# A change to a kernel

A Trainium2 kernel in raw Bass. Each change is traced through the code before it is run; then its result is given, and at the end why.

## The inputs

The reference program's inputs, by name, type and shape:

~~~text
L0_attn_a_x: float32 [8, 512, 128]
L0_attn_a_W_K: float32 [16, 64, 128]
L0_attn_a_W_Q: float32 [16, 64, 128]
L0_attn_a_W_V: float32 [16, 64, 128]
L0_attn_a_W_O: float32 [128, 1024]
L0_attn_b_attn_norm_w: float32 [128]
L0_attn_b_Wq: float32 [128, 1024]
L0_attn_b_Wk: float32 [128, 1024]
L0_attn_b_Wv: float32 [128, 1024]
L0_attn_b_Wo: float32 [1024, 128]
L0_attn_b_attn_out_norm_w: float32 [128]
L0_attn_b_mlp_norm_w: float32 [128]
L0_attn_b_Wgate: float32 [128, 512]
L0_attn_b_Wup: float32 [128, 512]
L0_attn_b_Wdown: float32 [512, 128]
L0_ffn_gamma: float32 [128]
L0_ffn_beta: float32 [128]
L0_ffn_Wr: float32 [128, 8]
L0_ffn_br: float32 [8]
L0_ffn_W1: float32 [8, 128, 512]
L0_ffn_b1: float32 [8, 512]
L0_ffn_W2: float32 [8, 512, 128]
L0_ffn_b2: float32 [8, 128]
~~~

## The kernel

This version passes the check below. Parts that the changes do not touch are left out, as marked.

~~~python
import concourse.bass as bass
from concourse import mybir
from contextlib import ExitStack, contextmanager
f32 = mybir.dt.float32
bf16 = mybir.dt.bfloat16
f32r = mybir.dt.float32r
u32 = mybir.dt.uint32
i32 = mybir.dt.int32
ALU = mybir.AluOpType
ACT = mybir.ActivationFunctionType
AX = mybir.AxisListType
P = 128
B, T, D = 8, 512, 128
NT = T // P
EPS = 1e-5
START = 8
MASKED = -1e10
HUGE = 3e38
HA, DHA = 16, 64
ND = HA * NT
HB, DB = 8, 128
# ... lines 22 to 30 left out
def build_hybrid(nc, x, W_K, W_Q, W_V, W_O, attn_norm_w, Wq, Wk, Wv, Wo, out_norm_w, mlp_norm_w,
                 Wgate, Wup, Wdown, gamma, beta, Wr, br, W1, b1, W2, b2, out):
    root = ExitStack()
    with root:
        def sb(name, shape, dt=f32, at=root):
            return at.enter_context(nc.sbuf_tensor(name, shape, dt))
        def sem(name, at=root):
            if at is root:
                return at.enter_context(nc.semaphore(name))
            handle = nc.alloc_semaphore(name=name)
            at.semaphores.append(handle)
            return handle
# ... lines 43 to 49 left out
        bank = [root.enter_context(nc.psum_tensor(f"bank{k}", [P, 512], f32)) for k in range(8)]
        x_sb = sb("x_sb", [P, (B + 1) * NT, D])
        z_sb = sb("z_sb", [P, (B + 1) * NT, D])
# ... lines 53 to 79 left out
        ident = sb("ident", [P, P])
        mask = sb("mask", [P, T])
# ... lines 82 to 89 left out
        yg = nc.dram_tensor("expert_out", (TOP * B * T + BLK, D), f32, kind="Internal").ap()
        s_x0, s_xload = sem("s_x0"), sem("s_xload")
        Wq_sb, Wk_sb = z_sb[:, 0:HB, :], z_sb[:, HB:2 * HB, :]
        Wv_sb = z_sb[:, 3 * HB:4 * HB, :].rearrange("p h v -> p (h v)")
# ... lines 94 to 96 left out
        s_big = sem("s_big")
        head_weights = root.enter_context(ExitStack())
        def by_pair(weights):
            return weights.rearrange("p h (t e) -> p (h t) e", e=P)
# ... lines 101 to 107 stand in the diff
            def __init__(self, at, raw):
                self.raw = raw
                self.rows = z_sb[0:E * FC + 5, 2 * HB + NT, :]
                self.zero = z_sb[:, 2 * HB + NT + 1, :]
# ... lines 112 to 114 left out
                self.prod, self.evac, self.low = sem("s_prod", at), sem("s_evac", at), sem("s_low", at)
# ... lines 116 to 134 left out
            def pool(self, pool):
# ... lines 136 to 140 left out
                nc.gpsimd.memset(mask[:, 0:T - P], 0.0).then_inc(self.const, 1)
# ... lines 142 to 153 left out
                nc.gpsimd.memset(z_sb[:, B * NT:, :], 0.0).then_inc(self.const, 1)
# ... lines 155 to 164 left out
                nc.gpsimd.iota(fill[:, :, D], pattern=[[P, BT]], base=(TOP - 1) * B * T, channel_multiplier=1,
# ... lines 166 to 178 left out
            def turn(self, pe, job):
                w, k = divmod(job, 2)
                pe.wait_ge(self.heads[w], 16)
                if job >= 6:
                    pe.wait_ge(self.evac, job - 1)
                    pe.wait_ge(self.low, job - 1)
                for m in range(4):
                    c = 4 * k + m
                    mm = nc.tensor.transpose(bank[self.BANKS[job]][:, m * P:(m + 1) * P],
                                             self.raw[w][:, c * P:(c + 1) * P], ident[:, :])
                mm.then_inc(self.prod, 1)
# ... lines 190 to 207 stand in the diff
                    out=lo[:, four, :], in0=bank[self.BANKS[job]][:, :].rearrange("p (h e) -> p h e", e=D),
                    scalar=DHA ** -0.5 if w == 0 else 1.0, in1=hi[:, four, :], op0=ALU.mult,
                    op1=ALU.subtract).then_inc(self.low, 1)
            def dve_cols(self, dve):
# ... lines 212 to 215 left out
        class Ahead:
            def __init__(self, name, at, kind, src, scale, bias, want_sum=False, want_htok=False,
# ... lines 218 to 225 left out
                if whole:
                    self.xnT = sb(name + "_xnT", [P, 2, T], at=at)
                if split:
                    self.hi = sb(name + "_xnT_hi", [P, 2, T], f32r, at=at)
                    self.lo = sb(name + "_xnT_lo", [P, 2, T], f32r, at=at)
# ... lines 231 to 243 left out
                self.tr = sem(name + "_transposed", at)
# ... lines 245 to 247 left out
            def tiles(self, b, where=None):
# ... lines 249 to 301 left out
            def dve_y_to(self, dve, b, u, where):
                for t in range(NT):
                    nc.vector.tensor_scalar(where[:, bass.ds(b * NT + t, 1), :], self.src[:, bass.ds(b * NT + t, 1), :],
                                            self.mv[:, u, t, 0:1], self.power[:, u, 0, t:t + 1],
                                            ALU.subtract, ALU.mult).then_inc(self.y, 1)
            def dve_normalise(self, dve, b, u):
                dve.wait_ge(self.rstd, START + ((2 * b + 2) if self.kind == LN_LN else (b + 1)))
                for t in range(NT):
# ... lines 310 to 315 left out
                    nc.vector.tensor_scalar(self.xn_sb[:, u, t:t + 1, 0:D], tile, mean, self.power[:, u, 5, t:t + 1],
                                            ALU.subtract, ALU.mult).then_inc(self.xn, 1)
                if self.in_place:
                    for t in range(NT):
                        tile = self.src[:, bass.ds(b * NT + t, 1), :]
                        nc.vector.tensor_scalar(tile, tile, self.power[:, u, 6, t:t + 1], self.power[:, u, 7, t:t + 1],
                                                ALU.mult, ALU.subtract).then_inc(self.y, 1)
# ... lines 323 to 331 left out
            def pe_transpose(self, pe, b, u):
                pe.wait_ge(self.xn, START + b * NT + NT)
                for t in range(NT):
                    mm = nc.tensor.transpose(self.bankT[:, t * P:(t + 1) * P], self.xn_sb[:, u, t, 0:D], ident[:, :])
                mm.then_inc(self.tr, 1)
            def act_evacuate(self, act, b, u, done):
                act.wait_ge(self.tr, START + b + 1)
                for out in ([self.hi] if self.split else []) + ([self.xnT] if self.whole else []):
                    if self.bias is not None:
                        ins = nc.scalar.activation(out[:, u, :], self.bankT[:, :], ACT.Identity, bias=self.bias,
                                                   scale=self.scale)
                    else:
                        ins = nc.scalar.activation(out[:, u, :], self.bankT[:, :], ACT.Copy, scale=self.scale)
                ins.then_inc(done, 1)
            def dve_low(self, dve, b, u, done):
                dve.wait_ge(done, START + b + 1)
                if self.scale is attn_norm_col:
                    nc.vector.scalar_tensor_tensor(out=self.lo[:, u, :], in0=self.bankT[:, :], scalar=self.scale,
                                                   in1=self.hi[:, u, :], op0=ALU.mult,
                                                   op1=ALU.subtract).then_inc(self.lo_ready, 1)
                    return
                nc.vector.tensor_tensor(self.lo[:, u, :], self.xnT[:, u, :] if self.whole else self.bankT[:, :],
                                        self.hi[:, u, :], ALU.subtract).then_inc(self.lo_ready, 1)
# ... lines 355 to 358 left out
        def begin(eng, *semaphores):
            for s in semaphores:
                eng.sem_inc(s, START)
# ... lines 362 to 372 left out
        def prime(pool, *semaphores):
            for s in semaphores:
                col = primed[0]
                primed[0] += 1
                pool.dma_start(spare[:, col:col + 1], z_sb[0:1, B * NT, col:col + 1]).then_inc(s, PRIMED)
# ... lines 378 to 380 left out
        class Route:
# ... lines 382 to 427 left out
            def pe_logits(self, pe, b, u):
                pe.wait_ge(self.xnT_ready, START + b + 1)
                pe.wait_ge(self.slot_ready, START + b)
                for t in range(NT):
                    mm = nc.tensor.matmul(self.bankR[:, t * E:(t + 1) * E], self.norm.xnT[:, u, t * P:(t + 1) * P],
                                          Wr_sb[:, :], start=True, stop=True)
                mm.then_inc(self.logits_ready, 1)
# ... lines 435 to 449 left out
            def act_exp(self, act, b, u):
                act.wait_ge(self.shifted_ready, START + b + 1)
                nc.scalar.activation(self.ex[:, :, :], self.shifted[:, :, :], ACT.Exp).then_inc(self.ex_ready, 1)
# ... lines 453 to 485 left out
            def pe_rank(self, pe, b, u):
                pe.wait_ge(self.sel_ready, START + b + 1)
                pe.wait_ge(self.run_ready, START + 2 * b + 2)
                c0 = NT * E
                nc.tensor.matmul(self.bankR[:, c0:2 * c0], before_bf[:, :], self.sel[:, :, :], start=True, stop=False)
                for d in range(1, NT):
                    nc.tensor.matmul(self.bankR[:, c0 + d * E:2 * c0], ones_bf[:, :], self.sel[:, 0:NT - d, :],
                                     start=False, stop=False, skip_group_check=True)
                nc.tensor.matmul(self.bankR[:, c0:2 * c0], ones_bf[:, :],
                                 run_bf[:, :].unsqueeze(1).to_broadcast([P, NT, E]), start=False,
                                 stop=True).then_inc(self.rank_ready, 1)
# ... lines 497 to 538 left out
        class Folding:
# ... lines 540 to 557 left out
            def pe(self, pe, experts):
                pe.wait_ge(s_lin, 48)
                job = 1
                for src in (Wq_sb, Wk_sb):
                    for k in range(2):
                        for m in range(4):
                            mm = nc.tensor.transpose(bank[job][:, m * P:(m + 1) * P], src[:, 4 * k + m, :], ident[:, :])
# ... lines 565 to 569 left out
                for e in range(E):
                    for c in range(FC):
                        mm = nc.tensor.matmul(bank[7][0:E, 0:D], self.rb1[:, e, c, :], W2_sb[:, e, c, :],
# ... lines 573 to 575 left out
                for k in range(2):
                    for m in range(4):
                        h = 4 * k + m
                        mm = nc.tensor.matmul(bank[job][:, m * D:(m + 1) * D], self.WqT[:, h, :], self.WkT[:, h, :],
# ... lines 580 to 582 left out
                for k in range(2):
                    for m in range(4):
                        h = 4 * k + m
                        mm = nc.tensor.transpose(bank[1 + k][:, m * P:(m + 1) * P], Wv_sb[:, h * DB:(h + 1) * DB],
# ... lines 587 to 589 left out
                for k in range(2):
                    pe.wait_ge(self.vo_copied, k + 1)
                    for m in range(4):
                        h = 4 * k + m
                        mm = nc.tensor.matmul(bank[3 + k][:, m * D:(m + 1) * D], self.WvT[:, h, :], Wo_sb[:, h, :],
# ... lines 595 to 633 left out
            def dve(self, dve):
# ... lines 635 to 648 left out
                for k in range(2):
                    four = slice(4 * k, 4 * k + 4)
                    dve.wait_ge(self.VO_hi_ready, k + 1)
                    nc.vector.scalar_tensor_tensor(
                        out=WVO_lo[:, four, DB:], in0=bank[3 + k][:, :].rearrange("p (h e) -> p h e", e=D),
                        scalar=DB ** 0.5, in1=WVO_hi[:, four, DB:], op0=ALU.mult,
                        op1=ALU.subtract).then_inc(self.low, 1)
# ... lines 656 to 664 left out
                nc.vector.tensor_tensor(WVO_lo[:, :, 0:DB], Wv_sb.rearrange("p (h v) -> p h v", v=DB),
                                        WVO_hi[:, :, 0:DB], ALU.subtract).then_inc(self.low, 1)
# ... lines 667 to 671 left out
        class Experts:
# ... lines 673 to 762 left out
            def pe_work(self, pe):
                begin(pe, self.transposed, *self.up_done, self.down_done)
                pe.wait_ge(self.plan_ready, 2)
                def transpose(k, k16):
                    pe.wait_ge(self.loaded, k16 + 16)
                    pe.wait_ge(self.xbT_ready, k)
                    for t in range(BT):
                        mm = nc.tensor.transpose(self.bankX[:, t * P:(t + 1) * P], self.xb[:, t, 0:D], ident[:, :])
                    mm.then_inc(self.transposed, 1)
                def expert(e, row, k, k16):
# ... lines 773 to 779 left out
                    for t in range(BT):
                        for c in range(FC):
                            if t == 0:
                                pe.wait_ge(self.hid_ready[c], k + 1)
                            mm = nc.tensor.matmul(self.bankY[:, t * D:(t + 1) * D], self.hid[:, c, t * P:(t + 1) * P],
                                                  W2_sb[:, e, c, :], start=(c == 0), stop=(c == FC - 1))
                    mm.then_inc(self.down_done, 1)
# ... lines 787 to 845 left out
        with stage() as st:
            PAIRS, HALVES = HA // 2, HA
            bankQ, bankK, bankZ, bankO = bank[0], bank[1], bank[2], bank[3]
            bankS = {"big": bank[4:6], "small": bank[6:8]}
            ahead = Ahead("a", st, LN, x_sb, 1.0, None, split=True, whole=False, bankT=bankQ)
            width = [P * (i + 1) for i in range(NT)]
            Q_hi, Q_lo = sb("Q_hi", [P, 2, T], f32r, at=st), sb("Q_lo", [P, 2, T], f32r, at=st)
            K_hi, K_lo = sb("K_hi", [P, 2, T], f32r, at=st), sb("K_lo", [P, 2, T], f32r, at=st)
# ... lines 854 to 860 stand in the diff
            warm = sb("warm", [P, NT], at=st)
            free = V_sb[:, :, :, :].rearrange("p r t d -> p (r t d)").rearrange("p (h e) -> p h e", e=D)
            folding = Folding(st, free, prob[:, 1, :, :].rearrange("p a s -> p (a s)")[:, 0:HB * D]
                              .rearrange("p (h e) -> p h e", e=D))
            experts = Experts("f1", st, hid=prob[:, 0, :, :].rearrange("p a s -> p (a s)")[:, 0:FC * BLK]
                              .rearrange("p (c s) -> p c s", s=BLK))
            route = Route("f1", st, bankQ)
            startup = Startup(st, [prob[:, k, :, :].rearrange("p a s -> p (a s)")[:, 0:HA * DHA] for k in range(4)])
            xnT_ready = sem("a_xnT_ready", st)
            q_done, k_done, v_done = sem("a_q_done", st), sem("a_k_done", st), sem("a_v_done", st)
            q_hi_ready, k_hi_ready = sem("a_q_hi_ready", st), sem("a_k_hi_ready", st)
            q_ready, k_ready, v_ready = sem("a_q_ready", st), sem("a_k_ready", st), sem("a_v_ready", st)
            scores_done = sem("a_scores_done", st)
            scores_seen = sem("a_scores_seen", st)
            masked = sem("a_masked", st)
# ... lines 876 to 885 stand in the diff
                         12: (route.dve_top, route.dve_topid, route.dve_ids),
                         13: (route.dve_is_k, route.dve_sel, route.dve_row_sel),
                         15: (route.dve_place, route.dve_picked, route.dve_slotf, route.dve_slots)}
# ... lines 889 to 893 left out
                return slice(0, wide) if which == "big" else slice(wide, 5 * P)
            ORDER = [("big", 0), ("big", 1), ("small", 0), ("small", 1)]
            AT = {"small": 0, "big": 1}
# ... lines 897 to 903 stand in the diff
                    def project_K(b, u, g):
                        pe.wait_ge(v_ready, START + b * PAIRS + g + 1)
                        matmul3(bankK[:, :], WKT_hi[:, g, :], WKT_lo[:, g, :], ahead.hi[:, u, :],
                                ahead.lo[:, u, :]).then_inc(k_done, 1)
                    def project_V(u, quarter, part):
                        pairs = slice(2 * quarter, 2 * quarter + 2)
                        for t in range(2):
                            tile = slice((2 * part + t) * P, (2 * part + t + 1) * P)
                            mm = matmul3(bankK[:, t * 256:(t + 1) * 256], ahead.hi[:, u, tile], ahead.lo[:, u, tile],
                                         WVT_hi[:, pairs, :], WVT_lo[:, pairs, :])
                        mm.then_inc(v_done, 1)
                    def scores(b, n):
                        g = n // 2
                        for which in ("big", "small"):
                            i = tiles_of(n)[which]
                            pe.wait_ge(masked, START + b * 64 + 4 * (n - 1) + (2 if which == "big" else 4))
                            if which == "big":
                                pe.wait_ge(q_ready, START + b * PAIRS + g + 1)
                                pe.wait_ge(k_ready, START + b * PAIRS + g + 1)
                            tile = slice(i * P, (i + 1) * P)
                            for left, right in ((K_hi, Q_hi), (K_hi, Q_lo), (K_lo, Q_hi)):
                                for a in range(2):
                                    r = slice(DHA * a, DHA * a + DHA)
                                    mm = nc.tensor.matmul(bankS[which][a][:, 0:width[i]], left[r, g % 2, tile],
                                                          right[r, g % 2, 0:width[i]], start=(right is Q_hi and left is K_hi),
                                                          stop=(left is K_lo))
                                    if left is K_lo:
                                        mm.then_inc(scores_done, 1)
                    def PV(b, m):
# ... lines 933 to 938 stand in the diff
                        for which in ("big", "small"):
                            for a in range(2):
                                heads = slice(DHA * a, DHA * a + DHA)
                                mm = nc.tensor.matmul(bankZ[heads, 0:width[tiles_of(m)[which]]],
                                                      Vs[:, m % 4, AT[which], heads],
                                                      prob[:, m % 4, a, columns_of(m, which)],
                                                      start=(m % 2 == 0 and which == "big"),
                                                      stop=(m % 2 == 1 and which == "small"), skip_group_check=True)
                        if m % 2 == 1:
                            mm.then_inc(z_done, 1)
# ... lines 949 to 970 stand in the diff
                                if n == ROUTE_TR + 1 and not first:
# ... lines 972 to 1008 stand in the diff
                    ahead.pe_transpose(pe, 0, 0)
                    startup.turn(pe, 4)
                    startup.turn(pe, 5)
                    pe.wait_ge(xnT_ready, START + 1)
                    pe.wait_ge(ahead.lo_ready, START + 1)
                    pe.wait_ge(startup.low, 4)
                    project_Q(0, 0, 0)
                    matmul3(bankK[:, :], WKT_hi[:, 0, :], WKT_lo[:, 0, :], ahead.hi[:, 0, :],
                            ahead.lo[:, 0, :]).then_inc(k_done, 1)
# ... lines 1018 to 1032 stand in the diff
                    experts.pe_count(pe, route)
                    pe.wait_ge(v_ready, START + B * PAIRS)
                    pe.wait_ge(zT_ready, START + B * PAIRS)
                    pe.wait_ge(x_done, START + B)
                    folding.pe(pe, experts)
# ... lines 1038 to 1044 stand in the diff
                    for job in range(4):
                        startup.high(act, job)
                    ahead.act_evacuate(act, 0, 0, xnT_ready)
                    startup.high(act, 4)
                    startup.high(act, 5)
                    def evac_Q(b, g):
                        act.wait_ge(q_done, START + b * PAIRS + g + 1)
                        nc.scalar.activation(Q_hi[:, g % 2, :], bankQ[:, :], ACT.Copy).then_inc(q_hi_ready, 1)
                    def evac_K(b, g):
                        act.wait_ge(k_done, START + b * PAIRS + g + 1)
                        nc.scalar.activation(K_hi[:, g % 2, :], bankK[:, :], ACT.Copy).then_inc(k_hi_ready, 1)
                    def evac_V(b, quarter, part):
                        act.wait_ge(v_done, START + b * PAIRS + 2 * quarter + part + 1)
                        if quarter >= 2 or not is_row(b, 0):
                            act.wait_ge(Vs_ready, START + b * HALVES + 4 * (quarter - 1))
                        nc.scalar.activation(V_sb[:, quarter % 2, 2 * part:2 * part + 2, :],
                                             bankK[:, :].rearrange("p (t d) -> p t d", t=2),
# ... lines 1062 to 1068 stand in the diff
                            g = n // 2
                            ahead_too = g < PAIRS - 1 or not last
                            for k, (which, a) in enumerate(ORDER):
                                t = AT[which]
                                act.wait_ge(masked, START + b * 64 + 4 * n + k + 1)
# ... lines 1074 to 1109 stand in the diff
                    experts.fill(act, range(E // 2, E), experts.filled[1])
# ... lines 1111 to 1117 stand in the diff
                    startup.lower(dve, 0)
                    startup.lower(dve, 1)
                    ahead.dve_normalise(dve, 0, 0)
                    startup.lower(dve, 2)
                    startup.lower(dve, 3)
                    ahead.dve_low(dve, 0, 0, xnT_ready)
                    startup.lower(dve, 4)
                    startup.lower(dve, 5)
                    def low_Q(b, g):
                        dve.wait_ge(q_hi_ready, START + b * PAIRS + g + 1)
                        nc.vector.tensor_tensor(Q_lo[:, g % 2, :], bankQ[:, :], Q_hi[:, g % 2, :],
                                                ALU.subtract).then_inc(q_ready, 1)
                    def low_K(b, g):
# ... lines 1131 to 1143 stand in the diff
                        dve.sem_inc(x_complete, 1)
                        route.norm.dve_stats(dve, b, u)
                    def row(b, u):
                        first, last = is_row(b, 0), is_row(b, B - 1)
                        for n in range(HALVES):
                            g = n // 2
                            for k, (which, a) in enumerate(ORDER):
                                t, i = AT[which], tiles_of(n)[which]
                                dve.wait_ge(scores_done, START + b * 64 + 4 * n + k + 1)
                                dve.sem_inc(scores_seen, 1)
                                nc.vector.tensor_tensor_reduce(
                                    out=prob[:, n % 4, a, columns_of(n, which)], in0=bankS[which][a][:, 0:width[i]],
                                    in1=mask[:, T - width[i]:], scale=-1.0, scalar=HUGE, op0=ALU.add, op1=ALU.min,
                                    accum_out=negmax[:, n % 4, t, a:a + 1]).then_inc(masked, 1)
                                if k == 1 and n >= 1:
# ... lines 1159 to 1171 stand in the diff
                            if not last:
                                if n == AHEAD_STATS:
                                    if first:
                                        dve.wait_ge(s_xload, 16 * (B - 1))
# ... lines 1176 to 1178 left out
                                if n == AHEAD_TR:
                                    ahead.dve_low(dve, b + 1, 1 - u, xnT_ready)
                            if not first:
# ... lines 1182 to 1184 left out
                                    route_stats(b - 1, 1 - u)
                                if n == ROUTE_NORM:
                                    route.dve_normalise(dve, b - 1, 1 - u)
                                for part in ROUTE_DVE.get(n, ()):
# ... lines 1189 to 1196 stand in the diff
                    for n in ROUTE_DVE:
                        for part in ROUTE_DVE[n]:
                            part(dve, B - 1, 1)
                    experts.dve_plan(dve)
# ... lines 1201 to 1204 left out
                def _(pool):
                    begin(pool, Vs_ready, *ahead.of_pool, *route.of_pool)
# ... lines 1207 to 1209 left out
                    def scale_V(b, m):
                        quarter, small, big = m // 4, tiles_of(m)["small"], tiles_of(m)["big"]
                        pair = slice(2 * DHA * (m // 2 % 2), 2 * DHA * (m // 2 % 2) + 2 * DHA)
                        pool.wait_ge(v_ready, START + b * PAIRS + 2 * quarter + 2)
                        pool.wait_ge(rinv_ready, START + b * HALVES + m + 1)
                        nc.gpsimd.tensor_tensor(
                            Vs[:, m % 4, :, :].rearrange("p t (a d) -> p t a d", a=2),
                            V_sb[:, quarter % 2, small:big + 1:big - small, pair].rearrange("p t (a d) -> p t a d", a=2),
                            rinv[:, m % 4, :, :].unsqueeze(3).to_broadcast([P, 2, 2, DHA]),
                            ALU.mult).then_inc(Vs_ready, 1)
                    def row(b, u):
                        first, last = is_row(b, 0), is_row(b, B - 1)
                        scatter_too = not first and not is_row(b, 1)
                        for n in range(HALVES):
# ... lines 1224 to 1307 left out
        def linear_attention_stage():
            with stage() as st:
# ... lines 1310 to 1322 left out
                bankJ, bankA, bankY, bankO = bank[0], bank[1], bank[2:4], bank[4:8]
# ... lines 1324 to 1340 left out
                with nc.Block() as block:
                    @block.tensor
                    def _(pe):
                        begin(pe, G_done, C_done, att_done, y_done, o_done, ahead.tr)
                        def project_G(q, u, h):
                            matmul3(bankJ[:, :], A_hi[:, h, :], A_lo[:, h, :], ahead.hi[:, u, :],
                                    ahead.lo[:, u, :]).then_inc(G_done, 1)
                        def gram(u):
                            for j in range(NT - 1):
                                mm = nc.tensor.matmul(
# ... lines 1351 to 1354 left out
                            mm.then_inc(C_done, 1)
                        def scores(b, u, s):
                            g, i = group_chunk(s)
                            tile = slice(i * P, (i + 1) * P)
                            if i == 0:
                                pe.wait_ge(G_ready, START + b * HB + 4 * g + 4)
# ... lines 1361 to 1377 left out
                        def outputs(b, s):
                            g, i = group_chunk(s)
                            pe.wait_ge(y_ready, START + b * NS + s + 1)
                            for pair in range(2):
                                pe.wait_ge(added, START + (b * NS + s - 2) * 4 + 2 * pair + 2)
                                for m in (2 * pair, 2 * pair + 1):
                                    h, cols_of_m = 4 * g + m, slice(m % 2 * (DB + D), (m % 2 + 1) * (DB + D))
                                    mm = matmul3(bankO[s % 2 * 2 + pair][:, cols_of_m],
                                                 yT_hi[:, s % 2, m * P:(m + 1) * P],
                                                 yT_lo[:, s % 2, m * P:(m + 1) * P], WVO_hi[:, h, :], WVO_lo[:, h, :])
                                mm.then_inc(o_done, 1)
                        def row(b, u):
                            first, last = is_row(b, 0), is_row(b, B - 1)
                            for s in range(NS):
                                scores(b, u, s)
                                if s == TR_AT and not last:
                                    pe.wait_ge(G_ready, START + b * HB + 4 + s)
                                    ahead.pe_transpose(pe, b + 1, 1 - u)
                                if s == C_AT and not last:
                                    pe.wait_ge(ahead.htok, START + b + 2)
                                    pe.wait_ge(G_ready, START + b * HB + 4 + s)
# ... lines 1399 to 1429 left out
                    def _(act):
# ... lines 1431 to 1453 left out
                        def row(b, u):
                            first, last = is_row(b, 0), is_row(b, B - 1)
# ... lines 1456 to 1487 left out
                    def _(pool):
# ... lines 1489 to 1502 left out
                        def row(b, u):
                            first, last = is_row(b, 0), is_row(b, B - 1)
# ... lines 1505 to 1522 left out
                    def _(dve):
                        begin(dve, att_ready, y_ready, G_ready, C_ready, added, *combine.of_dve, *ahead.of_dve)
                        def low(out, ps, high, ready):
# ... lines 1526 to 1561 left out
                        def row(b, u):
                            first, last = is_row(b, 0), is_row(b, B - 1)
# ... lines 1564 to 1608 left out
        def mlp_stage():
            with stage() as st:
# ... lines 1611 to 1618 left out
                xnT_ready = sem("m_xnT_ready", st)
                gate_done, up_done = sem("m_gate_done", st), sem("m_up_done", st)
                silu_ready, act_ready = sem("m_silu_ready", st), sem("m_act_ready", st)
                row_done = sem("m_row_done", st)
# ... lines 1623 to 1793 left out
~~~

## The check

Each version is built for the chip and then run in the instruction-level simulator with its race detector on. The run must end, and the outputs must be finite and agree with the reference within bounds. A version can fail by a data race, a semaphore race, a deadlock, NaN or inf, wrong values, a read of memory that it has not written, or a refusal by the build. The simulator fills memory that was never written with NaN and refuses most reads of bytes that still belong to an earlier tile.

## Change 1, to the kernel above

~~~diff
--- before.py
+++ after.py
@@ -101,7 +101,7 @@
         WQT_hi, WQT_lo = A_hi, A_lo
         WKT_hi, WKT_lo = by_pair(WVO_hi[:, 0:HB // 2, :]), by_pair(WVO_lo[:, 0:HB // 2, :])
         WVT_hi, WVT_lo = by_pair(WVO_hi[:, HB // 2:, :]), by_pair(WVO_lo[:, HB // 2:, :])
-        WOT_sb = sb("WOT_sb", [P, HA // 2, D], at=head_weights)
+        WOT_hi, WOT_lo = (sb("WOT_" + part, [P, HA // 2, D], f32r, at=head_weights) for part in ("hi", "lo"))
         class Startup:
             CONSTS = 21
             BANKS = (4, 5, 6, 7, 2, 3, 2, 3)
@@ -190,18 +190,19 @@
             def turn_rows(self, pe):
                 pe.wait_ge(self.small, 160)
                 pe.wait_ge(self.evac, 7)
+                pe.wait_ge(self.low, 7)
                 n = E * FC + 5
                 nc.tensor.transpose(bank[2][:, 0:n], self.rows, ident[0:n, 0:n]).then_inc(self.rows_turned, 1)
             def high(self, act, job):
                 w, k = divmod(job, 2)
-                dst = (WQT_hi, WKT_hi, WVT_hi, WOT_sb)[w]
+                dst = (WQT_hi, WKT_hi, WVT_hi, WOT_hi)[w]
                 act.wait_ge(self.prod, job + 1)
                 nc.scalar.activation(dst[:, 4 * k:4 * k + 4, :],
                                      bank[self.BANKS[job]][:, :].rearrange("p (h e) -> p h e", e=D),
                                      ACT.Copy, scale=DHA ** -0.5 if w == 0 else 1.0).then_inc(self.evac, 1)
             def lower(self, dve, job):
                 w, k = divmod(job, 2)
-                lo, hi = ((WQT_lo, WQT_hi), (WKT_lo, WKT_hi), (WVT_lo, WVT_hi))[w]
+                lo, hi = ((WQT_lo, WQT_hi), (WKT_lo, WKT_hi), (WVT_lo, WVT_hi), (WOT_lo, WOT_hi))[w]
                 four = slice(4 * k, 4 * k + 4)
                 dve.wait_ge(self.evac, job + 1)
                 nc.vector.scalar_tensor_tensor(
@@ -854,7 +855,8 @@
             V_sb = sb("Vh_sb", [P, 2, NT, 4 * DHA], at=st)
             Vs = sb("Vs", [P, 4, 2, 2 * DHA], at=st)
             prob = sb("prob", [P, 4, 2, 5 * P], at=st)
-            zT = sb("zT", [P, 2, T], at=st)
+            zT_hi, zT_lo = sb("zT_hi", [P, 2, T], f32r, at=st), sb("zT_lo", [P, 2, T], f32r, at=st)
+            outT = z_sb[:, 2 * HB:2 * HB + NT, :].rearrange("p t e -> p (t e)")
             negmax = sb("negmax", [P, 4, 2, 2], at=st)
             rowsum = sb("rowsum", [P, 4, 2, 2], at=st)
             rinv = sb("rinv", [P, 4, 2, 2], at=st)
@@ -876,10 +878,12 @@
             prob_ready = sem("a_prob_ready", st)
             rinv_ready = sem("a_rinv_ready", st)
             Vs_ready = sem("a_Vs_ready", st)
-            z_done, zT_ready = sem("a_z_done", st), sem("a_zT_ready", st)
+            z_done, zT_hi_ready, zT_ready = sem("a_z_done", st), sem("a_zT_hi_ready", st), sem("a_zT_ready", st)
+            outT_done, outT_ready = sem("a_outT_done", st), sem("a_outT_ready", st)
             row_done = sem("a_row_done", st)
             x_done = sem("a_x_done", st)
             x_complete = sem("a_x_complete", st)
+            TURN_AT = 3
             AHEAD_STATS, AHEAD_RSTD, AHEAD_NORM, AHEAD_TR = 0, 1, 3, 5
             X_ADD, ROUTE_STATS, ROUTE_RSTD, ROUTE_NORM, ROUTE_TR, ROUTE_LOGITS, ROUTE_RANK = 3, 4, 5, 7, 9, 11, 15
             ROUTE_DVE = {11: (route.dve_logit, route.dve_rmax, route.dve_shift),
@@ -897,7 +901,7 @@
             with nc.Block() as block:
                 @block.tensor
                 def _(pe):
-                    begin(pe, q_done, k_done, v_done, scores_done, z_done, row_done, ahead.tr, *route.of_pe)
+                    begin(pe, q_done, k_done, v_done, scores_done, z_done, outT_done, row_done, ahead.tr, *route.of_pe)
                     def project_Q(b, u, g):
                         matmul3(bankQ[:, :], WQT_hi[:, g, :], WQT_lo[:, g, :], ahead.hi[:, u, :],
                                 ahead.lo[:, u, :]).then_inc(q_done, 1)
@@ -933,6 +937,7 @@
                         if is_row(b, 0) and m == 0:
                             pe.wait_ge(startup.cols, 1)
                             pe.wait_ge(startup.evac, 8)
+                            pe.wait_ge(startup.low, 8)
                         if m % 2 == 0:
                             pe.wait_ge(zT_ready, START + b * PAIRS + m // 2)
                         pe.wait_ge(Vs_ready, START + b * HALVES + m + 1)
@@ -949,22 +954,36 @@
                     def out_of(b, g):
                         pe.wait_ge(zT_ready, START + b * PAIRS + g + 1)
                         if g == 0:
-                            pe.wait_ge(x_done, START + b)
+                            pe.wait_ge(outT_ready, START + b)
+                        for left, right in ((WOT_hi, zT_hi), (WOT_hi, zT_lo), (WOT_lo, zT_hi)):
+                            mm = nc.tensor.matmul(bankO[:, :], left[:, g, :], right[:, g % 2, :],
+                                                  start=(g == 0 and left is WOT_hi and right is zT_hi),
+                                                  stop=(g == PAIRS - 1 and left is WOT_lo))
+                        if g == PAIRS - 1:
+                            mm.then_inc(outT_done, 1)
+                    def turn_back(b):
+                        pe.wait_ge(outT_ready, START + b + 1)
                         for i in range(NT):
-                            mm = nc.tensor.matmul(bankO[:, i * D:(i + 1) * D], zT[:, g % 2, i * P:(i + 1) * P],
-                                                  WOT_sb[:, g, :], start=(g == 0 and i == 0), stop=(g == PAIRS - 1),
-                                                  skip_group_check=True)
-                        if g == PAIRS - 1:
-                            mm.then_inc(row_done, 1)
+                            mm = nc.tensor.transpose(bankQ[:, i * D:(i + 1) * D], outT[:, i * P:(i + 1) * P],
+                                                     ident[:, :])
+                        mm.then_inc(row_done, 1)
+                    def V_of(g):
+                        return (g + 1) // 2, (g + 1) % 2
                     def row(b, u):
                         first, last = is_row(b, 0), is_row(b, B - 1)
                         for n in range(HALVES):
                             g = n // 2
                             scores(b, n)
-                            ahead_too = g < PAIRS - 1 or not last
-                            if n % 2 == 0 and ahead_too:
+                            if n % 2 == 0:
+                                if g == PAIRS - 1 and last:
+                                    out_of(b, g - 2)
+                                    continue
+                                quarter, part = V_of(g)
+                                project_V(u if quarter < NT else 1 - u, quarter % NT, part)
                                 if g == 0 and not first and not is_row(b, 1):
                                     pe.wait_ge(route.step, START + (b - 2) * route.DVE_STEPS + route.PLACE)
+                                if n == TURN_AT + 1 and not first:
+                                    pe.wait_ge(x_done, START + b)
                                 if n == AHEAD_TR + 1 and not last:
                                     pe.wait_ge(xnT_ready, START + b + 2)
                                     pe.wait_ge(ahead.lo_ready, START + b + 2)
@@ -972,37 +991,37 @@
                                     pe.wait_ge(route.xnT_ready, START + b)
                                 if n == ROUTE_LOGITS + 1 and not first:
                                     pe.wait_ge(route.step, START + (b - 1) * route.DVE_STEPS + route.LOGIT)
-                                if g < PAIRS - 1:
-                                    project_Q(b, u, g + 1)
-                                    project_K(b, u, g + 1)
-                                else:
-                                    project_Q(b + 1, 1 - u, 0)
-                                    project_K(b + 1, 1 - u, 0)
-                            if n % 2 == 1:
-                                if ahead_too:
-                                    pe.wait_ge(q_ready, START + b * PAIRS + g + 2)
-                                if n == AHEAD_TR and not last:
-                                    ahead.pe_transpose(pe, b + 1, 1 - u)
-                                if n == ROUTE_TR and not first:
-                                    route.norm.pe_transpose(pe, b - 1, 1 - u)
-                                if n == ROUTE_LOGITS and not first:
-                                    route.pe_logits(pe, b - 1, 1 - u)
-                                if n == ROUTE_RANK and not first:
-                                    route.pe_rank(pe, b - 1, 1 - u)
-                                quarter = g // 2 + 1
-                                if quarter < NT or not last:
-                                    pe.wait_ge(k_ready, START + b * PAIRS + g + (2 if ahead_too else 1))
-                                    project_V(u if quarter < NT else 1 - u, quarter % NT, g % 2)
+                                here = (b, u, g + 1) if g < PAIRS - 1 else (b + 1, 1 - u, 0)
+                                project_Q(*here)
+                                if g >= 2:
+                                    out_of(b, g - 2)
+                                elif not first:
+                                    out_of(b - 1, PAIRS + g - 2)
+                                project_K(*here)
+                                continue
                             if n == 1 and first:
                                 startup.turn_rows(pe)
-                            if n >= 2:
+                            if g >= 1:
+                                PV(b, n - 3)
                                 PV(b, n - 2)
                             elif not first:
-                                PV(b - 1, HALVES + n - 2)
-                            if n % 2 == 0 and n >= 4:
-                                out_of(b, n // 2 - 2)
-                            elif n % 2 == 0 and not first:
-                                out_of(b - 1, PAIRS + n // 2 - 2)
+                                PV(b - 1, HALVES - 2)
+                                PV(b - 1, HALVES - 1)
+                            if n == TURN_AT and not first:
+                                pe.wait_ge(q_ready, START + b * PAIRS + g + 2)
+                                turn_back(b - 1)
+                            if n == AHEAD_TR and not last:
+                                pe.wait_ge(q_ready, START + b * PAIRS + g + 2)
+                                ahead.pe_transpose(pe, b + 1, 1 - u)
+                            if n == ROUTE_TR and not first:
+                                pe.wait_ge(q_ready, START + b * PAIRS + g + 2)
+                                route.norm.pe_transpose(pe, b - 1, 1 - u)
+                            if n == ROUTE_LOGITS and not first:
+                                pe.wait_ge(q_ready, START + b * PAIRS + g + 2)
+                                route.pe_logits(pe, b - 1, 1 - u)
+                            if n == ROUTE_RANK and not first:
+                                pe.wait_ge(q_ready, START + b * PAIRS + g + (1 if last else 2))
+                                route.pe_rank(pe, b - 1, 1 - u)
                     pe.wait_ge(startup.const, startup.CONSTS)
                     for job in range(4):
                         startup.turn(pe, job)
@@ -1018,15 +1037,16 @@
                     pe.wait_ge(startup.low, 6)
                     pe.wait_ge(k_ready, START + 1)
                     project_V(0, 0, 0)
-                    pe.wait_ge(v_ready, START + 1)
-                    project_V(0, 0, 1)
                     startup.turn(pe, 6)
                     startup.turn(pe, 7)
+                    pe.wait_ge(v_ready, START + 1)
                     each_row(pe, row)
                     PV(B - 1, HALVES - 2)
+                    PV(B - 1, HALVES - 1)
                     out_of(B - 1, PAIRS - 2)
-                    PV(B - 1, HALVES - 1)
                     out_of(B - 1, PAIRS - 1)
+                    turn_back(B - 1)
+                    pe.wait_ge(x_done, START + B)
                     route.norm.pe_transpose(pe, B - 1, 1)
                     route.pe_logits(pe, B - 1, 1)
                     route.pe_rank(pe, B - 1, 1)
@@ -1038,7 +1058,7 @@
                     experts.pe_work(pe)
                 @block.scalar
                 def _(act):
-                    begin(act, xnT_ready, q_hi_ready, k_hi_ready, v_ready, prob_ready, zT_ready, *route.of_act)
+                    begin(act, xnT_ready, q_hi_ready, k_hi_ready, v_ready, prob_ready, zT_hi_ready, outT_ready, *route.of_act)
                     startup.act_small(act)
                     act.wait_ge(startup.const, startup.CONSTS)
                     nc.scalar.activation(warm[:, :], half[:, :], ACT.Exp)
@@ -1062,7 +1082,10 @@
                                              ACT.Copy).then_inc(v_ready, 1)
                     def evac_z(b, g):
                         act.wait_ge(z_done, START + b * PAIRS + g + 1)
-                        nc.scalar.activation(zT[:, g % 2, :], bankZ[:, :], ACT.Copy).then_inc(zT_ready, 1)
+                        nc.scalar.activation(zT_hi[:, g % 2, :], bankZ[:, :], ACT.Copy).then_inc(zT_hi_ready, 1)
+                    def evac_out(b):
+                        act.wait_ge(outT_done, START + b + 1)
+                        nc.scalar.activation(outT[:, :], bankO[:, :], ACT.Copy).then_inc(outT_ready, 1)
                     def row(b, u):
                         first, last = is_row(b, 0), is_row(b, B - 1)
                         for n in range(HALVES):
@@ -1074,36 +1097,38 @@
                                 mine = prob[:, n % 4, a, columns_of(n, which)]
                                 nc.scalar.activation(mine, mine, ACT.Exp, scale=-1.0, bias=negmax[:, n % 4, t, a:a + 1],
                                                      accum_out=rowsum[:, n % 4, t, a:a + 1]).then_inc(prob_ready, 1)
-                                if n % 2 == 0 and ahead_too and k < 2:
-                                    evac = (evac_Q, evac_K)[k]
+                                if n % 2 == 0 and ahead_too and k == 0:
+                                    quarter, part = (g + 1) // 2, (g + 1) % 2
+                                    if quarter < NT:
+                                        evac_V(b, quarter, part)
+                                    else:
+                                        evac_V(b + 1, 0, part)
+                                if n % 2 == 0 and ahead_too and k % 3 == 0:
+                                    evac = (evac_Q, evac_K)[k // 3]
                                     if g < PAIRS - 1:
                                         evac(b, g + 1)
                                     else:
                                         evac(b + 1, 0)
-                                if n == AHEAD_TR and k == 0 and not last:
-                                    ahead.act_evacuate(act, b + 1, 1 - u, xnT_ready)
-                                if n == ROUTE_TR and k == 0 and not first:
-                                    route.norm.act_evacuate(act, b - 1, 1 - u, route.xnT_ready)
-                                if n % 2 == 1 and k == 1:
-                                    quarter = g // 2 + 1
-                                    if quarter < NT:
-                                        evac_V(b, quarter, g % 2)
-                                    elif not last:
-                                        evac_V(b + 1, 0, g % 2)
-                            if n == ROUTE_LOGITS and not first:
-                                route.act_exp(act, b - 1, 1 - u)
+                                if n == TURN_AT and k == 0 and not first:
+                                    evac_out(b - 1)
                             if n % 2 == 1 and n >= 3:
                                 evac_z(b, (n - 3) // 2)
                             elif n == 1 and not first:
                                 evac_z(b - 1, PAIRS - 1)
+                            if n == AHEAD_TR and not last:
+                                ahead.act_evacuate(act, b + 1, 1 - u, xnT_ready)
+                            if n == ROUTE_TR and not first:
+                                route.norm.act_evacuate(act, b - 1, 1 - u, route.xnT_ready)
+                            if n == ROUTE_LOGITS and not first:
+                                route.act_exp(act, b - 1, 1 - u)
                     evac_Q(0, 0)
                     evac_K(0, 0)
                     evac_V(0, 0, 0)
-                    evac_V(0, 0, 1)
                     startup.high(act, 6)
                     startup.high(act, 7)
                     each_row(act, row)
                     evac_z(B - 1, PAIRS - 1)
+                    evac_out(B - 1)
                     route.norm.act_evacuate(act, B - 1, 1, route.xnT_ready)
                     route.act_exp(act, B - 1, 1)
                     folding.act(act)
@@ -1111,7 +1136,7 @@
                     experts.act_work(act)
                 @block.vector
                 def _(dve):
-                    begin(dve, masked, q_ready, k_ready, rinv_ready, x_done, *ahead.of_dve, *route.of_dve)
+                    begin(dve, masked, q_ready, k_ready, rinv_ready, zT_ready, x_done, *ahead.of_dve, *route.of_dve)
                     route.dve_begin(dve)
                     dve.wait_ge(s_x0, 16)
                     ahead.dve_stats(dve, 0, 0)
@@ -1131,13 +1156,17 @@
                         dve.wait_ge(k_hi_ready, START + b * PAIRS + g + 1)
                         nc.vector.tensor_tensor(K_lo[:, g % 2, :], bankK[:, :], K_hi[:, g % 2, :],
                                                 ALU.subtract).then_inc(k_ready, 1)
+                    def low_z(b, g):
+                        dve.wait_ge(zT_hi_ready, START + b * PAIRS + g + 1)
+                        nc.vector.tensor_tensor(zT_lo[:, g % 2, :], bankZ[:, :], zT_hi[:, g % 2, :],
+                                                ALU.subtract).then_inc(zT_ready, 1)
                     def invert(b, n):
                         dve.wait_ge(prob_ready, START + b * 64 + 4 * n + 4)
                         nc.vector.reciprocal(rinv[:, n % 4, :, :], rowsum[:, n % 4, :, :]).then_inc(rinv_ready, 1)
                     def x_add(b):
                         dve.wait_ge(row_done, START + b + 1)
                         tiles = x_sb[:, bass.ds(b * NT, NT), :]
-                        nc.vector.tensor_tensor(tiles, tiles, bankO[:, :].rearrange("p (t e) -> p t e", e=D),
+                        nc.vector.tensor_tensor(tiles, tiles, bankQ[:, :].rearrange("p (t e) -> p t e", e=D),
                                                 ALU.add).then_inc(x_done, 1)
                     def route_stats(b, u):
                         dve.wait_ge(x_done, START + b + 1)
@@ -1159,13 +1188,18 @@
                                     invert(b, n - 1)
                                 elif k == 1 and not first:
                                     invert(b - 1, HALVES - 1)
-                            if n % 2 == 0:
-                                if g < PAIRS - 1:
-                                    low_Q(b, g + 1)
+                                if k == 1 and n % 2 == 1 and g < PAIRS - 1:
                                     low_K(b, g + 1)
-                                elif not last:
-                                    low_Q(b + 1, 0)
+                                elif k == 1 and n % 2 == 1 and not last:
                                     low_K(b + 1, 0)
+                                if k == 0 and n % 2 == 0 and g >= 2:
+                                    low_z(b, g - 2)
+                                elif k == 0 and n % 2 == 0 and not first:
+                                    low_z(b - 1, PAIRS + g - 2)
+                            if n % 2 == 0 and g < PAIRS - 1:
+                                low_Q(b, g + 1)
+                            elif n % 2 == 0 and not last:
+                                low_Q(b + 1, 0)
                             if first and n == 1:
                                 startup.dve_cols(dve)
                                 folding.dve_early(dve)
@@ -1189,8 +1223,12 @@
                                     part(dve, b - 1, 1 - u)
                     low_Q(0, 0)
                     low_K(0, 0)
+                    startup.lower(dve, 6)
+                    startup.lower(dve, 7)
                     each_row(dve, row)
                     invert(B - 1, HALVES - 1)
+                    low_z(B - 1, PAIRS - 2)
+                    low_z(B - 1, PAIRS - 1)
                     x_add(B - 1)
                     route_stats(B - 1, 1)
                     route.dve_normalise(dve, B - 1, 1)
~~~

### Trace

1. The diff, hunk by hunk.
 - `WOT_sb` (f32) becomes the f32r pair `WOT_hi`, `WOT_lo`.
 - `turn_rows` gains `self.low` 7; `high` writes `WOT_hi`; `lower` gains the pair for w = 3.
 - `zT` becomes `zT_hi`/`zT_lo`; `outT` is a view of `z_sb[:, 16:20, :]`.
 - New semaphores: `zT_hi_ready`, `outT_done`, `outT_ready`; new constant `TURN_AT = 3`.
 - PE: PV(0,0) waits for low 8; `out_of` accumulates the transposed output in bankO (bank 3); `turn_back` transposes it into bankQ (bank 0); V projections move to even n; PVs go in pairs at odd n.
 - ACT: `evac_z` fills `zT_hi`; `evac_out` is new; V, Q and K evacuations sit at k = 0, 0, 3 of even n; the norm evacuations move to the end of n.
 - DVE: `low_z` owns `zT_ready`; `x_add` reads bankQ; `low_K` moves to odd n, k = 1; startup lowers 6 and 7 are added; the tail gains two `low_z`.

2. Startup banks. BANKS gives jobs 4 and 6 bank 2, jobs 5 and 7 bank 3. Does job 6 overwrite bank 2 before DVE has read job 4? `turn` waits `self.evac` and `self.low` for job - 1 = 5, so jobs 0..4 are both copied and lowered. Job 7 waits 6, covering job 5. `turn_rows` reuses bank 2 and now waits low 7, which covers the new `lower(6)`. DVE issues lowers 6 and 7 before `each_row`, and ACT issues highs 6 and 7 before its rows, so low 7 comes without needing row 0. The first PV, into bank 2, waits evac 8, low 8 and cols 1; bank 3 is first accumulated later, at n = 4. WOT is thus complete before its first reader.

3. bankK and the V counter. `project_V(0,0,0)` gives v_done START+1. In row b at pair g, `V_of(g)` = ((g+1)//2, (g+1)%2), so the projection counts to START+8b+g+2. `evac_V` waits START+8b+2·quarter+part+1, which is the same number. `project_K(*here)` is called with g+1 and waits v_ready START+8b+g+2. At g = 7 the call is (b+1, 1-u, 0), waiting START+8(b+1)+1 = START+8b+9, again equal. Row 7 skips g = 7, so the total is 1 + 64 - 1 = 64, which meets the tail's `START + B * PAIRS`.
 Does `project_V` overwrite bankK while `low_K` reads it? `scores(b, 2g)` just before it waits k_ready START+8b+g+1, which is `low_K(b, g)`. At row 0, `evac_V(0,0,0)` is covered by the relocated `pe.wait_ge(v_ready, START + 1)`.

4. V_sb reuse. At n = 6, `evac_V(b,2,0)` waits Vs_ready START+16b+4, so scale_V 0..3 are done; rinv 3 comes from DVE at n = 4. At n = 14, `evac_V(b+1,0,0)` waits 16b+12, and rinv 11 comes at n = 12. `scale_V` for quarter 0 needs v_ready START+8b+2, given at n = 0. Quarter 3 needs START+8b+8, given at g = 6, n = 12, ahead of rinv 12. Neither overwrite nor starvation appears in the printed waits.

5. Ring depths after pairing the PVs. PV(m) for even m now runs at n = m+3, for odd m at n = m+2. `prob[:, n % 4]` is overwritten at n = m+4, after scores(m+4), which PE issues later than either; the Trainium skill states that matmuls start and complete in program order. `Vs[m % 4]` is rewritten only after rinv(m+4), which also depends on scores(m+4). `rinv` is rewritten at n = m+5. Four slots still suffice, though even m has only one iteration of slack.

6. bankZ and zT. PV(b, 2g) waits zT_ready START+8b+g, now raised by `low_z` after both ACT and DVE have read bank 2. DVE waits zT_hi_ready, raised by ACT, so those two readers never meet in the bank. `low_z(b, g-2)` is at n = 2g, k = 0; `evac_z(b, g-2)` is at the end of n = 2g-1; its PVs are m = 2g-4 and 2g-3, issued at n = 2g-1.
 Can this close a cycle? ACT's end of n = 2g-1 needs masked counts already passed by DVE. The PVs need rinv(2g-3), issued by DVE at n = 2g-2, k = 1. No dependency leads back to DVE at n = 2g.
 For the slots: `evac_z(b, g)` writes slot g % 2 after z_done from n = 2g+3; `out_of(b, g-2)`, the old reader, was issued at n = 2g+... more exactly g-2 is read at n = 2(g-2)+4 = 2g, earlier on PE. At the row edge, z 7 is written at n = 1 of the next row, and its slot's `out_of(b, 5)` ran at n = 14.

7. bankO and outT. For b ≥ 1, n = 0 and 2 issue out_of(b-1, 6) and (b-1, 7); the last raises outT_done to START+b. `evac_out(b-1)` at ACT n = 3, k = 0 waits exactly that and raises outT_ready to START+b. `turn_back(b-1)` at n = 3 waits START+b; `out_of(b, 0)` at n = 4 waits START+b too, so the new start flag cannot reach bank 3 before ACT has read it. `evac_out(b)` overwrites outT only after out_of(b, 7), behind turn_back(b-1) on PE.
 Flags: one start at g = 0, hi×hi; one stop at g = 7. Each matmul covers the whole [128, 512] bank, so clearing the bank is right. Algebra: WOT[d, e] against z[d, t] gives out[e, t]; four 128-column transposes give [token, e] blocks, matching `"p (t e) -> p t e"`. The dropped WOT_lo×zT_lo term is second order.

8. bankQ gains a user. `turn_back` at n = 3 waits q_ready START+8b+3, which is low_Q(b, 2) from n = 2. `project_Q` at n = 4 waits x_done START+b, after `x_add(b-1)`. The placement line for X_ADD is left out; the printed constant is X_ADD = 3, unchanged, and row_done arrives in PE's n = 3.
 At n = 5, 9 and 11 the transposes and logits wait q_ready g+2; the following even n waits for their readers as before. At n = 15 rank waits g+2, or g+1 in the last row, where n = 14 projects nothing.
 In the tail, `turn_back(B-1)` writes bank 0 where rank(B-2) lies. Is DVE's rank read finished? outT_ready START+8 rests on out_of(7), which rests on `low_z(B-1, 7)`, behind row 7's `ROUTE_DVE` entry 15 in DVE's FIFO queue. Then PE waits x_done START+B before the route transpose.

9. K path for a cycle. ACT n = 2g, k = 3 does `evac_K`, needing project_K, needing out_of(g-2), needing `low_z` at DVE n = 2g, k = 0. DVE k = 1..3 follow independently. `low_K` at n = 2g+1, k = 1 waits that evacuation; scores(2g+2) wait it. `low_Q` at the end of n = 2g needs ACT k = 0, whose waits on `v_done` and `q_done` need PE work issued earlier and the waits ahead of it on PE, and whose Vs_ready wait is the one traced in step 4. At n = 6, PE needs the ahead evacuation and low part, both at the end of n = 5, behind evac_z(b, 1), whose PVs precede the transpose. Acyclic.

10. Tail: PV 14 waits zT_ready START+56+7, which is `low_z(6)`, after invert(15). evac_z(6) was at ACT n = 15. PV 15, low_z(7), evac_out, turn_back, x_add follow in matching order; zT_ready ends at START+64, as folding needs.

11. Legality and space. zT and WOT parts are written as f32r by ACT and DVE; each DVE subtraction has one PSUM input. The `begin` lists cover all new counters, and zT_ready moved from ACT to DVE. Growth is 4 KiB for WOT and 4 KiB for zT per partition; the total cannot be formed.
 Does anything hold `z_sb[:, 16:20]`? Printed users are 0:16, 20, 21, 24:32 and 32:36. Lines 94 to 96 and the loads are left out; the printed claims miss slots 16..19.

12. Weighing: no printed line yields a fault. The riskiest new access is `turn_back` into bankQ, closed by the q_ready wait before it and the x_done wait after it. Residual risk lies in hidden users of z_sb slots 16..19 and in SBUF space. The forecast is a pass.

Verdict before the run: it passes the check (chance of passing: 83 in 100).

### Result

The version passed the check. It also gave the right result on a Trainium2 chip.

## Why change 1 passed

A near version failed with a data race:

~~~text
PsumBankConflict: PSUM bank conflict (core 0): PE WRITE(bank1) and the earlier Activation READ(bank1) both use PSUM bank 1, partitions 0-31, and nothing orders them: the earlier instruction is Activation instruction #21 and engine PE is only synchronized with Activation instructions through #20.
Prior Instruction I-4119 : ACT Activation wait:S[a_v_done]>=9 out=[dt.float32@Vh_sb_set:[[2048, 128], [1, 512]]] in=[dt.float32@bank1_set:[[512, 128], [1, 512]], 0, 1, 0] func=ActivationFunctionType.Copy  update:S[a_v_ready]++1
[cut]
~~~

From that version to this one:

~~~diff
--- before.py
+++ after.py
@@ -1040,4 +1040,5 @@
                     startup.turn(pe, 6)
                     startup.turn(pe, 7)
+                    pe.wait_ge(v_ready, START + 1)
                     each_row(pe, row)
                     PV(B - 1, HALVES - 2)
~~~

The tightest place is the start of row 0. `project_V(0, 0, 0)` fills bankK (bank 1) and `evac_V(0, 0, 0)` reads it. In row 0 at n = 0, `scores(b, n)` waits only for `q_ready` and `k_ready` at START+1 and for `masked` counts no higher than START, and `project_V(u if quarter < NT else 1 - u, quarter % NT, part)` then writes bankK with no wait of its own. The turns of jobs 6 and 7 in between wait at most for `self.evac` 6, raised by highs that ACT issues before that evacuation. The line `pe.wait_ge(v_ready, START + 1)` before `each_row(pe, row)` orders the write.

In later pairs the order follows from `project_K`, which waits for v_ready, and from scores, which wait for the `low_K` that follows it.

The near version lacks only that line. Its message names bank 1 and an ACT read that waits `S[a_v_done]>=9`, which is START+1, so that read is `evac_V(0, 0, 0)`. PE was synchronized only through ACT #20, and the read is #21. The PE instruction is cut off; likely it is row 0's first `project_V`.

The rule is in the message and in the Trainium skill's PSUM page: two engines on one bank and quadrant must be ordered, reads included. The chip run passed with the wait; no chip run of the version without it is shown.

The trace in hindsight. The forecast was right. Step 3 decided it: it asked about the first V evacuation and closed it with "the relocated `pe.wait_ge(v_ready, START + 1)`", the very line the near version lacks. Step 12 ranked `turn_back` into bankQ as riskiest; that access is closed as well, by the waits it quotes.



Step 8 left the placement of X_ADD to an omitted line, and step 11 left other users of z_sb slots 16 to 19 and the SBUF total open. The pass settles these for the check: the build had space, and no race, stale read or wrong value was reported. The right result on the chip agrees.

To carry over. When reordering moves a projection and its evacuation from the preamble into a loop's first trip, check that the preamble itself waits for the last reader of the shared PSUM bank, since waits that protect later trips through the loop's own chain may not cover the first.
